# A change to a kernel

A Trainium2 kernel in raw Bass. Each change is traced through the code before it is run; then its result is given, and at the end why.

## The inputs

The reference program's inputs, by name, type and shape:

~~~text
L0_attn_x: float32 [8, 512, 128]
L0_attn_W_DKV: float32 [128, 32]
L0_attn_W_UK: float32 [32, 128]
L0_attn_W_UV: float32 [32, 128]
L0_attn_W_UQ: float32 [128, 128]
L0_attn_W_O: float32 [128, 128]
L0_ffn_w_gate: float32 [352, 128]
L0_ffn_w_up: float32 [352, 128]
L0_ffn_w_down: float32 [128, 352]
L1_attn_qkv_w: float32 [384, 128]
L1_attn_qkv_b: float32 [384]
L1_attn_out_w: float32 [128, 128]
L1_attn_out_b: float32 [128]
L1_attn_decay_alpha: float32 [16]
L1_ffn_Wg: float32 [128, 32]
L1_ffn_W1: float32 [32, 128, 128]
L1_ffn_b1: float32 [32, 128]
L1_ffn_W2: float32 [32, 128, 128]
L1_ffn_b2: float32 [32, 128]
~~~

## The kernel

This version passes the check below. Parts that the changes do not touch are left out, as marked.

~~~python
from contextlib import ExitStack
import numpy as np
import concourse.bass as bass
from concourse import mybir
F32 = mybir.dt.float32
BF16 = mybir.dt.bfloat16
I32 = mybir.dt.int32
ALU = mybir.AluOpType
ACT = mybir.ActivationFunctionType
AX = mybir.AxisListType.X
P = 128
D = 128
SEQS = 8
T = 512
NT = T // P
TILES = SEQS * NT
HEADS = 16
# ... lines 18 to 21 left out
BLK = 16
EXPERTS = 32
SLOT_TILES = 96
HALF = HEADS // 2
# ... lines 26 to 36 left out
PRODUCT_ROWS = len(Q_PARTS) * HD
BIAS_ROWS = NT * 2 * 3
MAX_ROW = PRODUCT_ROWS + BIAS_ROWS
ROWS = MAX_ROW + 3
# ... lines 41 to 43 left out
def score_units(layer):
    a, b = [], []
    if layer == 1:
        a = [(i, [2 * p, 2 * p + 1]) for p in range(HALF // 2) for i in range(NT)]
        b = [(kt, [h]) for kt in range(NT) for h in range(HALF)]
    else:
        for i in (3, 2, 1, 0):
            n = {3: 2, 2: 2, 1: 4, 0: 8}[i]
            a += [(i, list(range(h, h + n))) for h in range(0, HALF, n)]
        for kt in range(NT):
            n = {0: 1, 1: 1, 2: 2, 3: 4}[kt]
            b += [(kt, list(range(h, h + n))) for h in range(0, HALF, n)]
# ... lines 56 to 61 stand in the diff
    a, b = score_units(layer)
    out = []
    if k == 0:
        out += [("PJ", p) for p in projections(layer)]
    units_a = list(range(len(a))) if k < 2 * SEQS else []
    units_b = list(range(len(b))) if k >= 2 else []
    side = []
    if 1 <= k <= 2 * SEQS:
        side.append(("MT", 0))
    if k % 2 == 0 and k < 2 * SEQS:
        side.append(("V", 0))
    if layer == 0 and k >= 4 and k % 2 == 0:
        side += [("LS", 0), ("LN", 0)]
    if k % 2 == 0 and k // 2 + 1 < SEQS:
        side += [("PN", p) for p in projections(layer)]
    if k % 2 == 1 and k >= 3:
        side.append(("OT", 0))
# ... lines 79 to 81 left out
        side += [(what, e) for what in ("EX", "EH", "EY") for e in range(STEP_GROUPS)]
    if layer == 1 and k in (AFTER, AFTER + 1):
        side += [(what, b) for b in range(4 * (k - AFTER), 4 * (k - AFTER) + 4) for what in ("CT", "CB")]
    held = 4 if (k % 2 == 1 and k >= 3 and units_a) else 0
# ... lines 86 to 91 stand in the diff
        if s < len(body_a) and next_a <= s:
            out.append(("A", body_a[next_a]))
            next_a += 1
        if side and side[0] == ("EH", 1):
            out.append(side.pop(0))
            if next_a < len(body_a):
                out.append(("A", body_a[next_a]))
                next_a += 1
            out.append(side.pop(0))
# ... lines 101 to 114 stand in the diff
        if late_a:
            out.append(("A", late_a[0]))
            for n, item in enumerate(tail):
                out += [item, ("A", late_a[n + 1])]
# ... lines 119 to 122 left out
    if layer == 1 and k < 4:
        routed = []
        for item in out:
            routed.append(item)
# ... lines 127 to 131 left out
class Counts:
# ... lines 133 to 136 left out
        self.round = self.c[FIRST + ROUND_STEPS] - self.c[FIRST]
        assert self.c[AFTER] - self.c[FIRST] == ROUNDS * self.round
    def at(self, k, g):
        return self.c[k] + g * self.round if FIRST <= k < FIRST + ROUND_STEPS else self.c[k]
# ... lines 141 to 152 left out
        self.ctx = ExitStack()
    def sb(self, name, shape, dt=F32, ctx=None):
        return (ctx or self.ctx).enter_context(self.nc.sbuf_tensor(name, shape, dt))
    def pb(self, name, shape, dt=F32, ctx=None):
        return (ctx or self.ctx).enter_context(self.nc.psum_tensor(name, shape, dt))
    def sem(self, name, ctx=None):
        return (ctx or self.ctx).enter_context(self.nc.semaphore(name))
    def dram(self, name, shape, dt=F32):
        return self.nc.dram_tensor(name, shape, dt, kind="Internal").ap()
def load_constants(n, f):
    nc, I = n.nc, n.ins
# ... lines 164 to 170 left out
    n.zeros = n.sb("zeros", [P, T])
    n.ones_b = n.sb("ones_b", [P, P], BF16)
    n.upper = n.sb("upper", [P, P], BF16)
    n.xnT_dram = n.dram("xnT_dram", (SEQS, D, T))
# ... lines 175 to 178 left out
    n.xs_dram = n.dram("xs", (LOAD_TILES * P, D))
    n.ys_dram = n.dram("ys", (SLOT_TILES * P, D))
    n.xnT1_dram = n.dram("xnT1_dram", (SEQS, D, T))
    n.const_sem = n.sem("constants_loaded")
# ... lines 183 to 189 stand in the diff
    n.qrows = n.dram("qrows", (HEADS, BIAS_ROWS, T), BF16)
    A = HEADS + 1
    n.aw = {}
    n.aw_loaded = [n.sem(f"attention_weights_loaded{x}") for x in range(2)]
# ... lines 194 to 198 left out
    with ExitStack() as k, nc.Block() as block:
# ... lines 200 to 209 left out
        def _(act):
            act.wait_ge(v, 2)
            act.activation(e[:], neg[:], ACT.Exp).then_inc(a, 1)
# ... lines 213 to 215 left out
        def _(sp):
# ... lines 217 to 238 left out
        def _(pool):
# ... lines 240 to 243 left out
        def _(dve):
# ... lines 245 to 277 left out
def quant_scales(dve, ab, am, sc, rs, half, sem, base):
    dve.tensor_reduce(am, ab, AX, ALU.max).then_inc(sem, 1)
    dve.wait_ge(sem, base + 1)
    dve.tensor_scalar(sc, am, 1.0 / 6.0, 1e-12, ALU.mult, ALU.max).then_inc(sem, 1)
    dve.wait_ge(sem, base + 2)
    dve.tensor_scalar(half, sc, 0.5, None, ALU.mult).then_inc(sem, 1)
    dve.reciprocal(rs, sc).then_inc(sem, 1)
def quant_grid(dve, a, u, t, sem, base):
    quant_grid_first(dve, a, u, t, sem, base)
    quant_grid_middle(dve, a, u, t, sem, base)
    quant_grid_last(dve, a, u, t, sem, base)
def quant_grid_first(dve, a, u, t, sem, base):
    dve.tensor_scalar(u, a, 5.0, 2.0, ALU.is_gt, ALU.mult).then_inc(sem, 1)
    dve.tensor_scalar(t, a, MIDS_LOW[0], None, ALU.is_gt).then_inc(sem, 1)
    dve.wait_ge(sem, base + 1)
    dve.scalar_tensor_tensor(u, a, 3.5, u, ALU.is_gt, ALU.add).then_inc(sem, 1)
    dve.wait_ge(sem, base + 2)
    dve.scalar_tensor_tensor(t, a, MIDS_LOW[1], t, ALU.is_gt, ALU.add).then_inc(sem, 1)
def quant_grid_middle(dve, a, u, t, sem, base):
    dve.wait_ge(sem, base + 3)
    dve.scalar_tensor_tensor(u, a, 2.5, u, ALU.is_gt, ALU.add).then_inc(sem, 1)
    dve.wait_ge(sem, base + 4)
    dve.scalar_tensor_tensor(t, a, MIDS_LOW[2], t, ALU.is_gt, ALU.add).then_inc(sem, 1)
def quant_grid_last(dve, a, u, t, sem, base):
    dve.wait_ge(sem, base + 6)
    dve.scalar_tensor_tensor(t, a, MIDS_LOW[3], t, ALU.is_gt, ALU.add).then_inc(sem, 1)
    dve.wait_ge(sem, base + 7)
    dve.scalar_tensor_tensor(t, u, 2.0, t, ALU.mult, ALU.add).then_inc(sem, 1)
# ... lines 306 to 310 left out
def layernorm_stats(n, layer):
    nc = n.nc
    with ExitStack() as c:
# ... lines 314 to 319 left out
        with nc.Block() as block:
            @block.vector
            def _(dve):
# ... lines 323 to 328 left out
                dve.tensor_tensor(n.mean[:], st[:, :, 1], st[:, :, 4], ALU.add).then_inc(s, 1)
                dve.tensor_tensor(dm[:], st[:, :, 1], st[:, :, 4], ALU.subtract).then_inc(s, 1)
                dve.tensor_tensor(m2[:], st[:, :, 2], st[:, :, 5], ALU.add).then_inc(s, 1)
# ... lines 332 to 335 left out
                dve.scalar_tensor_tensor(m2[:], dm[:], float(P // 4), m2[:], ALU.mult, ALU.add).then_inc(s, 1)
                dve.wait_ge(s, v + 6)
                dve.tensor_scalar(m2[:], m2[:], 1.0 / D, EPS, ALU.mult, ALU.add).then_inc(s, 1)
# ... lines 339 to 342 left out
            def _(act):
                act.wait_ge(s, TILES + 7)
                act.activation(sd[:], m2[:], ACT.Sqrt).then_inc(s_sd, 1)
def prepare_ffn_weights(n, c):
    nc, I = n.nc, n.ins
    W = 2 * FFC * D + FF
    n.wguT = n.sb("wguT", [P, 2 * FF], ctx=c)
    n.wdT = n.sb("wdT", [P, FFC, D], ctx=c)
    with ExitStack() as k:
# ... lines 352 to 356 left out
        am, sc, rs, hs = (n.sb(f"w_{x}", [P, W // BLK], ctx=k) for x in ("am", "sc", "rs", "hs"))
# ... lines 358 to 362 left out
        with nc.Block() as block:
            @block.scalar
            def _(act):
# ... lines 366 to 368 left out
                act.activation(n.wguT[:, 0:FF], ps[:, 0, 0:FF], ACT.Copy).then_inc(kept, 1)
                act.activation(n.wguT[:, FF:2 * FF], ps[:, 1, 0:FF], ACT.Copy).then_inc(kept, 1)
                act.wait_ge(turned, 3)
                act.activation(n.wdT[:, 0:2, :], ps[:, 2, 0:2 * D].rearrange("p (c d) -> p c d", c=2),
                               ACT.Copy).then_inc(kept, 1)
# ... lines 374 to 376 left out
            def _(dve):
# ... lines 378 to 382 left out
            def _(pool):
# ... lines 384 to 391 left out
            def _(pe):
# ... lines 393 to 410 left out
    for it in (-2, -1, 0, 1):
        iteration(it, 0)
    with engine.Fori(0, 2) as g:
        for it in (2, 3):
            iteration(it, g)
    for it in range(6, SEQS + 1):
        iteration(it, 0)
def ffn(n):
    nc = n.nc
    HW = NT * FF
    with ExitStack() as c:
# ... lines 422 to 441 left out
        S = {x: n.sem("ffn_" + x, c) for x in (
            "normed", "xn_turned", "xn_kept", "x_split", "x_scaled", "x_div", "x_grid", "x_q",
            "xq_turned", "xq_kept", "gate_up", "silu", "h_ready", "h_split", "h_scaled", "h_div",
            "h_grid", "h_q", "hq_turned", "hq_kept", "down", "added")}
# ... lines 446 to 448 left out
        with nc.Block() as block:
            @block.sync
            def _(sp):
# ... lines 452 to 466 left out
            def _(dve):
# ... lines 468 to 513 left out
                def s10(b, p):
                    dve.wait_ge(S["down"], b + 1)
                    xv = n.x[:, bass.ds(b * NT, NT), :]
                    dve.tensor_tensor(xv, ps_d[:], xv, ALU.add).then_inc(S["added"], 1)
                run_ffn_steps(dve, [(1, s3), (0, s6), (2, s1), (0, s8), (0, s8_middle), (-1, s10), (1, s5),
                                    (0, s8_last), (1, s5_rest)])
                dve.wait_ge(S["added"], SEQS)
            @block.scalar
            def _(act):
# ... lines 523 to 529 left out
                def a1_rest(b, p):
# ... lines 531 to 533 left out
                    act.activation(xnT[:, p, :], ps_n[:], ACT.Copy).then_inc(S["xn_kept"], 1)
                def a5(b, p):
# ... lines 536 to 538 left out
                    act.activation(xqT[:], ps_x[:], ACT.Copy).then_inc(S["xq_kept"], 1)
# ... lines 540 to 553 left out
                def a10(b, p):
                    for q in range(FFC):
# ... lines 556 to 559 left out
                        act.activation(hqT[0:r, q, :], ps_h[0:r, :], ACT.Copy).then_inc(S["hq_kept"], 1)
                run_ffn_steps(act, [(0, a6), (-1, a10), (2, a1), (2, a1_rest), (1, a5)])
            @block.gpsimd
            def _(pool):
# ... lines 564 to 571 left out
                def scale(w, b, p):
                    pool.wait_ge(S[w + "_grid"], GRID_INC * (b + 1))
                    v = blocks(buf[w + "t"][:, p])
                    pool.tensor_tensor(v, v, bc(buf[w + "hs"][:, p], BLK), ALU.mult).then_inc(S[w + "_q"], 1)
# ... lines 576 to 583 left out
            def _(pe):
# ... lines 585 to 625 left out
def allocate_attention_weights(n, c, layer):
    rows = {"q": P, "k": P, "v": P, "o": P, "bv": 1, "bo": 1, "dkv": P, "bq": P, "bqs": P, "bk": P}
# ... lines 628 to 631 left out
    I, a = n.ins, n.aw[layer]
# ... lines 633 to 649 left out
def prepare_values(n):
    n.V = n.sb("V", [P, 2, NT, 4, 4, 32])
    zeroed, ones = n.sem("V_zeroed"), n.sem("V_ones")
    with n.nc.Block() as block:
        @block.vector
        def _(dve):
            dve.memset(n.V[:], 0.0).then_inc(zeroed, 1)
            dve.wait_ge(zeroed, 1)
            for r in range(4):
                col = 16 * (1 - r // 2) + r % 2
                for p in range(2):
                    dve.memset(n.V[:, p, :, r, :, col], 1.0).then_inc(ones, 1)
            dve.wait_ge(ones, 8)
def attention(n, layer):
    nc, I = n.nc, n.ins
    with ExitStack() as c:
        L = f"a{layer}_"
        wq, wk, wv, wo, bk, bqs, bv, bo, wdkv = (n.aw[layer].get(x) for x in ("q", "k", "v", "o", "bk", "bqs", "bv", "bo", "dkv"))
        ckv = n.sb(L + "ckv", [LATENT, 2, T], ctx=c) if layer == 0 else None
        Q, K, V = n.Q, n.K, n.V
        xnT = n.sb(L + "xnT", [P, 2, T], ctx=c)
# ... lines 671 to 679 stand in the diff
        ONT = n.sb(L + "ONT", [P, T], ctx=c)
        psA = n.pb(L + "psA", [P, 2, 2, T], ctx=c)
        psB = n.pb(L + "psB", [P, 2, T], ctx=c)
        psO = n.pb(L + "psO", [P, T], ctx=c)
        psM = n.pb(L + "psM", [P, T], ctx=c)
        scr = n.dram(L + "stack", (2, 2, HEADS, PRODUCT_ROWS, T), BF16)
        a_ready = n.sem(L + "scores_for_max_ready", c)
        a_free = n.sem(L + "maxima_taken", c)
        b_ready = n.sem(L + "scores_for_exp_ready", c)
        p_ready = n.sem(L + "exp_ready", c)
        pv_done = n.sem(L + "pv_done", c)
        misc_ready = n.sem(L + "misc_ready", c)
        misc_free = n.sem(L + "misc_read", c)
        o_copied = n.sem(L + "outputs_copied", c)
        den_ready = n.sem(L + "den_ready", c)
        split_step = n.sem(L + "split_step", c)
        parts_ready = n.sem(L + "parts_ready", c)
        parts_written = n.sem(L + "parts_written", c)
        xnT_loaded = [n.sem(L + f"xnT_loaded{p}", c) for p in range(2)]
        stack_loaded = [n.sem(L + f"stack_loaded{s}", c) for s in range(4)]
        max_ready = n.sem(L + "max_parts_ready", c)
        max_loaded = [n.sem(L + f"max_loaded{s}", c) for s in range(4)]
        if layer == 0:
# ... lines 703 to 706 left out
            ln_step, sd_ready, xn_ready, xnT1_stored, eyes = (
                n.sem(x, c) for x in ("ln_step", "sd_ready", "xn_ready", "xnT1_stored", "alpha_eyes"))
            bias_rows = n.sem("bias_rows_loaded", c)
            bias_scaled, xn_copied = n.sem("bias_scaled", c), n.sem("xn_copied", c)
# ... lines 711 to 720 stand in the diff
        def misc_index(k, g, pos):
            return nM.at(k, g) + sum(x[0] in MISC for x in scripts[k][:pos])
        def loads(hb, g):
            return hb // 4 + 1 + g
        if layer == 1:
# ... lines 726 to 734 left out
            E = EXPERTS
# ... lines 736 to 744 left out
            hot0, hot1, count = (n.slots_flat[:, tail + j * TILES * E // 2:tail + (j + 1) * TILES * E // 2].bitcast(BF16)
# ... lines 746 to 755 left out
            placed = n.sem("slots_filled", c)
            xs_loaded = [n.sem(f"slots_loaded{e}", c) for e in range(G3)]
            w_loaded = [n.sem(f"expert_loaded{e}", c) for e in range(G3)]
            ys_stored = [n.sem(f"results_stored{e}", c) for e in range(G3)]
            gathered = [n.sem(f"gathered{q}", c) for q in range(4)]
            added = n.sem("choices_added", c)
            out_stored = n.sem("out_stored", c)
# ... lines 763 to 768 stand in the diff
            @block.sync
            def _(sp):
                def load_xnT(b, p):
                    sp.dma_start(xnT[:, p, :], xnT_dram[bass.ds(b, 1)].rearrange("o d t -> d (o t)")
                                 ).then_inc(xnT_loaded[p], 16)
                def write_parts(k, g, p, last):
                    q_done = nQK.at(k, g) + (2 if k == 0 and p == 1 else 0) + 2
                    copies = [(s, r, part) for s, which in enumerate((Q_PARTS, K_PARTS)) for r, part in enumerate(which)]
                    if not last:
                        sp.wait_ge(parts_ready, q_done)
                    for s, r, part in (copies[-1:] if last else copies[:-1]):
                        sp.dma_start(scr[p, s, :, r * HD:(r + 1) * HD, :], parts[:, s, part, :]).then_inc(parts_written, 16)
                    if not last:
                        return
                    sp.wait_ge(parts_written, 16 * 12 * (q_done // 2) if isinstance(q_done, int)
                               else 16 * 12 * (nQK.at(k, 0) // 2 + 1) + 16 * 12 * (nQK.round // 2) * g)
                def write_first(which):
                    sp.wait_ge(parts_ready, which + 1)
                    for r, part in enumerate((Q_PARTS, K_PARTS)[which]):
                        sp.dma_start(scr[0, which, :, r * HD:(r + 1) * HD, :], parts[:, which, part, :]).then_inc(parts_written, 16)
# ... lines 789 to 804 left out
                def step(k, g):
                    if k == 0:
                        load_xnT(1, 1)
                    for pos, (what, arg) in enumerate(scripts[k]):
# ... lines 809 to 817 left out
                        elif what == "MT":
                            sp.wait_ge(max_ready, nMT.at(k, g) + 1)
                            for s in range(3):
                                sp.dma_start(Q[MAX_ROW + s:MAX_ROW + s + 1, (k - 1) % 4],
                                             mparts[:, (k - 1) % 2, s, :]).then_inc(max_loaded[(k - 1) % 4], 16)
                            if k % 2 == 0 and k // 2 + 1 < SEQS:
                                load_xnT(k // 2 + 1 + 2 * g, (k // 2 + 1) % 2)
                        elif what == "EY":
                            group = STEP_GROUPS * (k - FIRST) + arg + STEP_GROUPS * ROUND_STEPS * g
                            sp.wait_ge(misc_free, misc_index(k, g, pos) + 1)
# ... lines 828 to 831 left out
                        elif what == "XT":
                            sp.wait_ge(misc_free, misc_index(k, g, pos) + 1)
                            sp.dma_start(n.xnT1_dram[bass.ds(ln_sequence(k, g), 1)].rearrange("o d t -> d (o t)"),
                                         xnT1[:]).then_inc(xnT1_stored, 16)
                    if k + 2 < 2 * SEQS:
                        if k >= 2:
                            sp.wait_ge(b_ready, nB.at(k, g) + len(units_b))
# ... lines 839 to 843 left out
                    if layer == 0 and k >= AFTER:
                        slot = (k - 2) % 4
                        sp.wait_ge(b_ready, nB.at(k, g) + len(units_b))
# ... lines 847 to 860 left out
                if layer == 0:
                    sp.wait_ge(xnT1_stored, 16 * SEQS)
                    sp.wait_ge(bias_rows, 16 * 4)
                    sp.wait_ge(n.aw_loaded[1], 16 * 23)
                else:
                    sp.wait_ge(misc_free, nM.at(STEPS, 0))
                    store_x(SEQS - 1, SEQS)
                    sp.wait_ge(out_stored, 16 * SEQS)
            @block.tensor
            def _(pe):
                def step(k, g):
                    t = k % 2
                    for pos, (what, arg) in enumerate(scripts[k]):
# ... lines 874 to 901 left out
                        elif what == "MT":
                            pe.wait_ge(a_free, nA.at(k, g))
# ... lines 904 to 948 left out
                        elif what == "A":
                            i, heads = units_a[arg]
# ... lines 951 to 964 left out
                        elif what == "B":
                            kt, heads = units_b[arg]
                            u = nB.at(k, g) + arg
# ... lines 968 to 970 left out
                            if nB.c[k] + arg >= 2:
                                pe.wait_ge(p_ready, u - 1)
                            q0 = 0 if layer == 1 else kt * P
                            w = T - q0
                            for x, h in enumerate(heads):
                                o = psB[:, arg % 2, x * w:(x + 1) * w]
                                pe.matmul(o, K[:, slot, h, kt * P:(kt + 1) * P], Q[:, slot, h, q0:T],
                                          start=True, stop=False)
# ... lines 979 to 998 stand in the diff
                            for i in range(NT):
                                m = pe.transpose(psM[:, i * P:(i + 1) * P], Ob[:, arg, i * P:(i + 1) * P], n.ident[:])
                            m.then_inc(misc_ready, 1)
                        elif what == "ONT":
                            for i in range(NT):
                                m = pe.transpose(psM[:, i * P:(i + 1) * P], ON[:, i, :], n.ident[:])
                            m.then_inc(misc_ready, 1)
                        elif what == "WO":
                            for i in range(NT):
                                o = psM[:, i * D:(i + 1) * D]
# ... lines 1009 to 1020 left out
            def _(act):
                def project(k, g, pos, b, arg):
                    idx = misc_index(k, g, pos)
                    act.wait_ge(misc_ready, idx + 1)
                    if arg == "C":
                        act.activation(ckv[:, b % 2, :], psM[0:LATENT, :], ACT.Copy).then_inc(misc_free, 1)
                        return
                    s = "QK".index(arg)
                    done = nQK.at(k, g) + (2 if what_is(k, pos) == "PN" and k == 0 else 0)
                    if not (isinstance(done, int) and done == 0):
                        act.wait_ge(parts_ready, done)
# ... lines 1032 to 1036 left out
                    f = ACT.Copy if layer == 0 else ACT.Identity
                    act.activation(qkf[:, s, :], psM[:], f, bias=bias, scale=scale)
                    act.activation(parts[:, s, 0, :], psM[:], f, bias=bias, scale=scale).then_inc(misc_free, 1)
                def what_is(k, pos):
                    return scripts[k][pos][0]
                def step(k, g):
                    for pos, (what, arg) in enumerate(scripts[k]):
                        if what in ("PJ", "PN"):
                            project(k, g, pos, 0 if what == "PJ" else k // 2 + 1, arg)
                        elif what == "MT":
                            act.wait_ge(misc_ready, misc_index(k, g, pos) + 1)
                            if k > 1:
                                act.wait_ge(max_ready, nMT.at(k, g))
# ... lines 1050 to 1067 stand in the diff
                            act.wait_ge(ln_step, 12 * b + 11)
                            act.activation(sd[:], m2[:], ACT.Sqrt).then_inc(sd_ready, 1)
                        elif what == "XT":
                            act.wait_ge(misc_ready, misc_index(k, g, pos) + 1)
                            if k > 4:
                                act.wait_ge(xnT1_stored, 16 * ln_sequence(k, g))
                            act.activation(xnT1[:], psM[:], ACT.Copy).then_inc(misc_free, 1)
                        elif what == "R" and arg == 0:
                            act.wait_ge(shifted, 1)
                            act.activation(pr, pr, ACT.Exp).then_inc(acted, 1)
                        elif what == "R" and arg == 6:
                            act.wait_ge(gap_ready, 1)
                            act.activation(small[:, 6, :], small[:, 6, :], ACT.Exp).then_inc(acted, 1)
                        elif what == "CT":
# ... lines 1082 to 1084 left out
                            act.wait_ge(misc_ready, misc_index(k, g, pos) + 1)
                            act.activation(ct, psM[0:E, :], ACT.Copy).then_inc(misc_free, 1)
                        elif what == "EH":
                            act.wait_ge(misc_ready, misc_index(k, g, pos) + 1)
# ... lines 1089 to 1092 left out
                        elif what == "ONT":
                            act.wait_ge(misc_ready, misc_index(k, g, pos) + 1)
                            act.activation(ONT[:], psM[:], ACT.Copy).then_inc(misc_free, 1)
                run_steps(act, step)
                if layer == 0:
                    act.wait_ge(n.aw_loaded[1], 16 * 23)
                    act.activation(n.aw[1]["bqs"][:], n.aw[1]["bq"][:], ACT.Copy, scale=SCALE).then_inc(bias_scaled, 1)
                    act.wait_ge(bias_scaled, 1)
            @block.vector
            def _(dve):
# ... lines 1103 to 1189 left out
                def add_choices(t):
                    dve.wait_ge(gathered[t // 4 % 4], 128 * (t // 16 + 1))
                    for j in range(2):
                        if j:
                            dve.wait_ge(added, 2 * t + 1)
                        dve.scalar_tensor_tensor(n.x[:, t, :], got[:, t % 16, j, :], n.weights[:, j, t:t + 1],
                                                 n.x[:, t, :], ALU.mult, ALU.add).then_inc(added, 1)
                def step(k, g):
                    for pos, (what, arg) in enumerate(scripts[k]):
                        if what == "A":
                            i, heads = units_a[arg]
                            par = (nA.c[k] + arg) % 2
                            w = T if layer == 1 else (i + 1) * P
                            if arg == 0 and k >= 2:
                                dve.wait_ge(misc_ready, nM.at(k, g))
                            dve.wait_ge(a_ready, nA.at(k, g) + arg + 1)
# ... lines 1206 to 1209 left out
                            if layer == 1 and k == AFTER + 1:
                                if arg == 0:
                                    dve.wait_ge(misc_free, nM.at(k, 0))
                                add_choices(arg)
                        elif what == "LS":
                            b = ln_sequence(k, g)
                            base = 12 * b
                            if isinstance(b, int):
                                dve.wait_ge(misc_free, misc_index(k, g, pos))
# ... lines 1219 to 1221 left out
                            dve.wait_ge(ln_step, base + 4)
                            dve.tensor_tensor(mean[:], stats[:, :, 1], stats[:, :, 4], ALU.add).then_inc(ln_step, 1)
                            dve.tensor_tensor(dm[:], stats[:, :, 1], stats[:, :, 4], ALU.subtract).then_inc(ln_step, 1)
                            dve.tensor_tensor(m2[:], stats[:, :, 2], stats[:, :, 5], ALU.add).then_inc(ln_step, 1)
                            dve.wait_ge(ln_step, base + 7)
                            dve.tensor_scalar(mean[:], mean[:], 0.5, None, ALU.mult).then_inc(ln_step, 1)
                            dve.tensor_tensor(dm[:], dm[:], dm[:], ALU.mult).then_inc(ln_step, 1)
                            dve.wait_ge(ln_step, base + 9)
                            dve.scalar_tensor_tensor(m2[:], dm[:], float(P // 4), m2[:], ALU.mult, ALU.add).then_inc(ln_step, 1)
                            dve.wait_ge(ln_step, base + 10)
                            dve.tensor_scalar(m2[:], m2[:], 1.0 / D, EPS, ALU.mult, ALU.add).then_inc(ln_step, 1)
                        elif what == "LN":
# ... lines 1234 to 1237 left out
                            if k > 4:
                                dve.wait_ge(xn_copied, b)
# ... lines 1240 to 1245 left out
                        elif what == "LG":
                            dve.wait_ge(misc_ready, misc_index(k, g, pos) + 1)
# ... lines 1248 to 1252 left out
                        elif what in ("RS", "RC"):
                            dve.wait_ge(misc_ready, misc_index(k, g, pos) + 1)
                            dst = sums[0] if what == "RS" else before
                            dve.tensor_copy(dst[:, arg * TILES // 2:(arg + 1) * TILES // 2, :],
                                            psM[:].rearrange("p (t e) -> p t e", e=E)).then_inc(misc_free, 1)
                        elif what == "CB":
                            dve.wait_ge(misc_ready, misc_index(k, g, pos) + 1)
                            xv = n.x[:, arg * NT:(arg + 1) * NT, :]
                            dve.tensor_tensor(xv, psM[:].rearrange("p (i d) -> p i d", d=D), xv, ALU.add).then_inc(misc_free, 1)
                        elif what == "EX":
                            dve.wait_ge(misc_ready, misc_index(k, g, pos) + 1)
                            dve.tensor_copy(xT[:, arg], psM[:]).then_inc(misc_free, 1)
                        elif what == "EY":
                            dve.wait_ge(misc_ready, misc_index(k, g, pos) + 1)
                            dve.tensor_copy(ys[:, arg].rearrange("p t d -> p (t d)"), psM[:]).then_inc(misc_free, 1)
# ... lines 1268 to 1274 stand in the diff
                            m.then_inc(misc_free, 1)
                        elif what == "OT":
                            dve.wait_ge(misc_ready, misc_index(k, g, pos) + 1)
                            o = psM[:].rearrange("p (m w) -> p m w", w=32)
                            den, val = 16 * (1 - arg), 16 * arg
                            dve.reciprocal(rden[:, arg], o[:, :, den:den + 2]).then_inc(den_ready, 1)
                            dve.wait_ge(den_ready, nOT.at(k, g) + arg + 1)
# ... lines 1282 to 1287 left out
                        elif what == "WO":
                            dve.wait_ge(misc_ready, misc_index(k, g, pos) + 1)
# ... lines 1290 to 1293 left out
                            dve.tensor_tensor(xv, psM[:].rearrange("p (i d) -> p i d", i=NT), xv, ALU.add).then_inc(misc_free, 1)
                    if layer == 1 and k == 16:
                        dve.wait_ge(misc_free, nM.at(k, 0))
# ... lines 1297 to 1299 left out
                dve.wait_ge(misc_free, nM.at(STEPS, 0))
            @block.gpsimd
            def _(pool):
                nS = Counts([3 * sum((x[0] in ("PJ", "PN") and x[1] != "C") or x[0] == "MT" for x in scripts[k])
# ... lines 1304 to 1310 left out
                def gather(t0):
                    for t in range(t0, t0 + 16):
                        if t >= 16 and t % 4 == 0:
                            pool.wait_ge(added, 2 * (t - 12))
                        for j in range(2):
                            pool.indirect_dma_start(
# ... lines 1317 to 1326 stand in the diff
                    count = 0
# ... lines 1328 to 1347 stand in the diff
                        pool.wait_ge(xn_copied, SEQS)
                        for x in range(3):
                            m = pool.tensor_tensor(
                                n.alpha_eye[:, :, x, :], n.ident[:].unsqueeze(1).broadcast_to([P, HEADS, P]),
                                n.alpha_parts[:, x, 1:].unsqueeze(2).broadcast_to([P, HEADS, P]), ALU.mult)
                        m.then_inc(eyes, 1)
# ... lines 1354 to 1359 stand in the diff
                    elif layer == 1 and k in (AFTER, AFTER + 1):
                        if k == AFTER:
                            for e in range(STEP_GROUPS):
# ... lines 1363 to 1368 stand in the diff
    n = Net(nc, ins, out)
    with n.ctx:
        n.mean = n.sb("mean", [P, TILES])
# ... lines 1372 to 1390 left out
def const_arrays():
    i = np.arange(P)
    rows = np.zeros((ROWS - PRODUCT_ROWS, T), np.float32)
    t = np.arange(T)
    for kt in range(NT):
# ... lines 1396 to 1401 left out
    for kt in range(NT):
# ... lines 1403 to 1436 left out
~~~

## The check

Each version is built for the chip and then run in the instruction-level simulator with its race detector on. The run must end, and the outputs must be finite and agree with the reference within bounds. A version can fail by a data race, a semaphore race, a deadlock, NaN or inf, wrong values, a read of memory that it has not written, or a refusal by the build. The simulator fills memory that was never written with NaN and refuses most reads of bytes that still belong to an earlier tile.

## Change 1, to the kernel above

~~~diff
--- before.py
+++ after.py
@@ -56,6 +56,19 @@
     return a, b
 STEPS = 2 * SEQS + 2
 PV_LAG = 2
+RING = 8
+MAX_AT = 96
+def value_groups(layer):
+    units = score_units(layer)[1]
+    groups, heads = [], 4
+    for m, (kt, hs) in enumerate(units):
+        if heads == 4:
+            groups.append([])
+            heads = 0
+        groups[-1].append(m)
+        heads += len(hs)
+    assert heads == 4
+    return groups
 def projections(layer):
     return ["C", "Q", "K"] if layer == 0 else ["Q", "K"]
 def script(layer, k):
@@ -86,6 +99,8 @@
     body_a = units_a[:len(units_a) - held]
     late_a = units_a[len(units_a) - held:]
     done_b = 0
+    groups = value_groups(layer) if units_b else []
+    due = 0
     n_slots = max(len(body_a), 1)
     next_a = 0
     for s in range(n_slots):
@@ -101,14 +116,15 @@
         upto = len(units_b) * (s + 1) // n_slots
         while done_b < upto:
             out.append(("B", done_b))
-            if done_b >= PV_LAG:
-                out.append(("PV", done_b - PV_LAG))
+            if due < len(groups) and done_b >= groups[due][-1] + PV_LAG:
+                out.append(("PV", due))
+                due += 1
             done_b += 1
         if side and side[0] != ("EH", 1) and (s % 2 == 1 or (len(side) > (n_slots - s) // 2 and s)):
             out.append(side.pop(0))
     out += side
     if units_b:
-        out += [("PV", m) for m in range(len(units_b) - PV_LAG, len(units_b))]
+        out += [("PV", m) for m in range(due, len(groups))]
         out.append(("OC", 0))
     if k % 2 == 1 and k >= 3:
         tail = [("OT", 1), ("ONT", 0), ("WO", 0)]
@@ -183,7 +199,9 @@
     n.x_sem = n.sem("x_loaded")
     n.memset_sem = n.sem("ones_set")
     n.Q = n.sb("Q", [ROWS, 4, HALF, T], BF16)
-    n.K = n.sb("K", [ROWS, 4, HALF, T], BF16)
+    n.K_all = n.sb("K", [P, 4, HALF, T], BF16)
+    n.K = n.K_all[0:ROWS]
+    n.negmax = n.K_all[MAX_AT:MAX_AT + HALF]
     n.k_const = n.sem("key_rows_loaded")
     n.q_zeroed = n.sem("query_rows_zeroed")
     x_v = I["L0_attn_x"].rearrange("b (i p) d -> p (b i) d", p=P)
@@ -671,9 +689,9 @@
         qkf = n.sb(L + "qkf", [P, 2, T], ctx=c)
         parts = n.sb(L + "parts", [P, 2, 3, T], BF16, ctx=c)
         maxes = n.sb(L + "maxes", [P, 2, NT, HALF], ctx=c)
-        nm = n.sb(L + "nm", [HALF, T], ctx=c)
-        mparts = n.sb(L + "mparts", [HALF, 2, 3, T], BF16, ctx=c)
-        Pt = n.sb(L + "Pt", [P, 4, T], ctx=c)
+        nm = n.negmax[:, 0, 0:2, :].rearrange("p a t -> p (a t)").bitcast(F32)
+        mparts = n.negmax[:, 1:3, 0:3, :]
+        Pt = n.sb(L + "Pt", [P, RING, T], ctx=c)
         Ob = n.sb(L + "Ob", [P, 2, T], ctx=c)
         rden = n.sb(L + "rden", [P, 2, 4 * NT, 2], ctx=c)
         ON = n.sb(L + "ON", [P, NT, D], ctx=c)
@@ -711,10 +729,14 @@
         xnT_dram = n.xnT_dram if layer == 0 else n.xnT1_dram
         xn_all = n.slots_flat[:, 0:TILES * D].rearrange("p (t d) -> p t d", d=D)
         units_a, units_b = score_units(layer)
+        groups = value_groups(layer)
+        group_of = [j for j, units in enumerate(groups) for _ in units]
         scripts = [script(layer, k) for k in range(STEPS)]
         def counts(*kinds):
             return Counts([sum(x[0] in kinds for x in scripts[k]) for k in range(STEPS)])
         nA, nB, nM, nO = counts("A"), counts("B"), counts(*MISC), counts("OC")
+        nPV = counts("PV")
+        assert nB.round % RING == 0
         nMT = counts("MT")
         nQK = Counts([sum(x[0] in ("PJ", "PN") and x[1] != "C" for x in scripts[k]) for k in range(STEPS)])
         nOT = counts("OT")
@@ -763,6 +785,8 @@
             out_v = n.out.rearrange("b (i p) d -> p (b i) d", p=P)
         def ln_sequence(k, g):
             return (k - 4) // 2 + 2 * g if k % 2 == 0 else SEQS - 1
+        def ln_done(k, g):
+            return (k - 3) // 2 + 2 * g
         def expert_round(k, g):
             return k - FIRST + 1 + ROUND_STEPS * g
         with nc.Block() as block:
@@ -979,20 +1003,20 @@
                                 m = diagonal(pe, o[:, kt * P - q0:(kt + 1) * P - q0], HALF * t + h, n.mask_k, 3)
                             m.then_inc(b_ready, 1)
                         elif what == "PV":
-                            kt, heads = units_b[arg]
-                            u = nB.at(k, g) + arg
                             if arg == 0 and nO.c[k]:
                                 pe.wait_ge(o_copied, nO.at(k, g))
-                            pe.wait_ge(p_ready, u + 1)
-                            q0 = 0 if layer == 1 else kt * P
-                            w = T - q0
+                            pe.wait_ge(p_ready, nB.at(k, g) + groups[arg][-1] + 1)
                             b = (k - 2) // 2
-                            for x, h in enumerate(heads):
-                                r, j = (HALF * t + h) // 4, h % 4
-                                m = pe.matmul(psO[32 * j:32 * (j + 1), q0:T], V[:, b % 2, kt, r, j, :],
-                                              Pt[:, (nB.c[k] + arg) % 4, x * w:(x + 1) * w],
-                                              start=(kt == 0 and h < 4), stop=(kt == NT - 1 and h >= 4),
-                                              skip_group_check=True)
+                            for unit in groups[arg]:
+                                kt, heads = units_b[unit]
+                                q0 = 0 if layer == 1 else kt * P
+                                w = T - q0
+                                for x, h in enumerate(heads):
+                                    r, j = (HALF * t + h) // 4, h % 4
+                                    m = pe.matmul(psO[32 * j:32 * (j + 1), q0:T], V[:, b % 2, kt, r, j, :],
+                                                  Pt[:, (nB.c[k] + unit) % RING, x * w:(x + 1) * w],
+                                                  start=(kt == 0 and h < 4), stop=(kt == NT - 1 and h >= 4),
+                                                  skip_group_check=True)
                             m.then_inc(pv_done, 1)
                         elif what == "OT":
                             pe.wait_ge(o_copied, nO.at(k, g) + arg)
@@ -1050,18 +1074,20 @@
                             if k > 2:
                                 hb = k - 3
                                 act.wait_ge(max_loaded[hb % 4], 48 * loads(hb, g))
-                            act.activation(nm[:], psM[0:HALF, :], ACT.Copy)
+                            act.activation(nm, psM[0:HALF, :], ACT.Copy)
                             act.activation(mparts[:, (k - 1) % 2, 0, :], psM[0:HALF, :], ACT.Copy).then_inc(misc_free, 1)
                         elif what == "B":
                             kt, heads = units_b[arg]
                             u = nB.at(k, g) + arg
                             w = len(heads) * (T if layer == 1 else T - kt * P)
                             act.wait_ge(b_ready, u + 1)
-                            if nB.c[k] + arg >= 4:
-                                act.wait_ge(pv_done, u - 3)
-                            act.activation(Pt[:, (nB.c[k] + arg) % 4, 0:w], psB[:, arg % 2, 0:w], ACT.Exp).then_inc(p_ready, 1)
+                            if nB.c[k] + arg >= RING:
+                                behind = arg - RING
+                                act.wait_ge(pv_done, nPV.at(k, g) + group_of[behind] + 1 -
+                                            (len(groups) if behind < 0 else 0))
+                            act.activation(Pt[:, (nB.c[k] + arg) % RING, 0:w], psB[:, arg % 2, 0:w], ACT.Exp).then_inc(p_ready, 1)
                         elif what == "OC":
-                            act.wait_ge(pv_done, nB.at(k, g) + len(units_b))
+                            act.wait_ge(pv_done, nPV.at(k, g) + len(groups))
                             act.activation(Ob[:, k % 2, :], psO[:], ACT.Copy).then_inc(o_copied, 1)
                         elif what == "LS":
                             b = ln_sequence(k, g)
@@ -1268,7 +1294,7 @@
                         elif what == "V":
                             dve.wait_ge(misc_ready, misc_index(k, g, pos) + 1)
                             if k > 2:
-                                dve.wait_ge(pv_done, nB.at(k, g))
+                                dve.wait_ge(pv_done, nPV.at(k, g))
                             src = psM[:].rearrange("p (i r j d) -> p i r j d", i=NT, r=4, j=4)
                             for r in range(4):
                                 m = dve.tensor_copy(V[:, (k // 2) % 2, :, r, :, HD * r:HD * (r + 1)], src[:, :, r])
@@ -1317,10 +1343,10 @@
                                 out=got[:, t % 16, j, :], out_offset=None, in_=n.ys_dram,
                                 in_offset=bass.IndirectOffsetOnAxis(ap=n.slots[:, j, t:t + 1], axis=0)
                             ).then_inc(gathered[t // 4 % 4], 16)
-                def split(f, parts3, base, done):
+                def split(f, parts3, zeros, base, done):
                     pool.tensor_tensor(f, f, parts3[0], ALU.subtract).then_inc(split_step, 1)
                     pool.wait_ge(split_step, base + 1)
-                    pool.tensor_tensor(parts3[1], f, n.zeros[0:f.shape[0], :], ALU.add).then_inc(split_step, 1)
+                    pool.tensor_tensor(parts3[1], f, zeros, ALU.add).then_inc(split_step, 1)
                     pool.wait_ge(split_step, base + 2)
                     pool.tensor_tensor(parts3[2], f, parts3[1], ALU.subtract).then_inc(done, 1)
                 def step(k, g):
@@ -1328,20 +1354,28 @@
                     for pos, (what, arg) in enumerate(scripts[k]):
                         base = (nS.at(k, g) // 3 * 2 if isinstance(nS.at(k, g), int)
                                 else nS.at(k, 0) // 3 * 2 + nS.round // 3 * 2 * g)
+                        rows = [x for x in scripts[k][:pos] if x[0] == "MT" or x[0] in ("PJ", "PN") and x[1] != "C"]
                         if what in ("PJ", "PN") and arg != "C":
                             pool.wait_ge(misc_free, misc_index(k, g, pos) + 1)
+                            if k >= 1:
+                                pool.wait_ge(max_ready, nMT.at(k, g) + sum(x[0] == "MT" for x in rows))
                             s = "QK".index(arg)
-                            split(qkf[:, s, :], [parts[:, s, x, :] for x in range(3)], base + 2 * count, parts_ready)
+                            split(qkf[:, s, :], [parts[:, s, x, :] for x in range(3)], n.zeros[:], base + 2 * count, parts_ready)
                             count += 1
                         elif what == "MT":
                             pool.wait_ge(misc_free, misc_index(k, g, pos) + 1)
-                            split(nm[:], [mparts[:, (k - 1) % 2, x, :] for x in range(3)], base + 2 * count, max_ready)
+                            pool.wait_ge(parts_ready, nQK.at(k, g) + sum(x[0] != "MT" for x in rows))
+                            if layer == 0 and k > 4:
+                                pool.wait_ge(xn_copied, ln_done(k, g))
+                            split(nm, [mparts[:, (k - 1) % 2, x, :] for x in range(3)], n.zeros[MAX_AT:MAX_AT + HALF, :], base + 2 * count, max_ready)
                             count += 1
                             if layer == 1 and k in (4, 5):
+                                pool.wait_ge(max_ready, nMT.at(k, g) + 1)
                                 scatter(16 * k - 56, 16 * k - 48)
                         elif what == "LN":
                             b = ln_sequence(k, g)
                             pool.wait_ge(xn_ready, b + 1)
+                            pool.wait_ge(max_ready, nMT.at(k, g) + sum(x[0] == "MT" for x in rows))
                             pool.tensor_tensor(xn_all[:, bass.ds(b * NT, NT), :], xn1[:],
                                                n.zeros[:].rearrange("p (i d) -> p i d", d=D), ALU.add).then_inc(xn_copied, 1)
                     if layer == 0 and k == STEPS - 1:
@@ -1354,6 +1388,7 @@
                         pool.wait_ge(eyes, 1)
                     if layer == 1 and k == 3:
                         pool.wait_ge(slots_ready, 1)
+                        pool.wait_ge(max_ready, nMT.at(k + 1, g))
                         scatter(0, 8)
                     elif layer == 1 and k == 4:
                         scatter(16, 24)
@@ -1363,6 +1398,7 @@
                                 pool.wait_ge(ys_stored[e], 16 * len(EXPERT_STEPS))
                                 pool.wait_ge(xs_loaded[e], 16 * (len(EXPERT_STEPS) + 1))
                                 pool.wait_ge(w_loaded[e], 16 * GROUP * (len(EXPERT_STEPS) + 1))
+                        pool.wait_ge(max_ready, min(nMT.at(k + 1, g), 2 * SEQS))
                         gather(16 * (k - AFTER))
                 run_steps(pool, step)
 def program(nc, ins, out):
~~~

### Trace

1. The hunks in order.
   - `value_groups` and `RING = 8`, `MAX_AT = 96`: new grouping of exp units.
   - `script`: one `PV` per group, paced by `due`; the tail drains `range(due, len(groups))`.
   - `n.K` becomes a view of `K_all` on all 128 partitions; `n.negmax` is partitions 96 to 103 of it.
   - `nm` and `mparts` become views of `negmax`; `Pt` goes from 4 to 8 slots.
   - New `groups`, `group_of`, `nPV` and an assert; new `ln_done`.
   - PE `PV`: loops over a group's units, one `pv_done` per group.
   - ACT `B`, `OC` and DVE `V`: waits on `pv_done` recounted.
   - Pool: `split` takes `zeros`; new waits on `max_ready`, `parts_ready`, `xn_copied` before splits, `LN`, scatter and gather.

2. Groups. Layer 0 has 8, 8, 4 and 2 units with 1, 1, 2 and 4 heads, 22 in all. Starting with `heads = 4` opens a group at once; groups are [0-3], [4-7], [8-11], [12-15], [16,17], [18,19], [20], [21], so 8. Layer 1 has 32 units of one head and 8 groups of four. `assert heads == 4` holds in both. A group never mixes kt values.

3. Ring assert. `ln_sequence` advances by `2*g` with a sequence every two steps, so a round is four steps: 88 units in layer 0 and 128 in layer 1. Both divide by 8, so `(nB.c[k] + arg) % RING` names the same slot in each round.

4. Can `Pt` be overwritten before its values are used? ACT for unit u waits on the group of u-8. Layer 0, k=2, unit 8: `group_of[0]` = 0, wait 1. Unit 20: unit 12 is in group 3, wait 4. For k=3, `nB.c` = 22, unit 0 uses slot 6; `behind` = -8 and `group_of[-8]` is unit 14, group 3: wait 8 + 3 + 1 - 8 = 4. Unit 14 used slot 14 % 8 = 6, the same slot. Unit 7 at k=3: `group_of[-1]` = 7, wait 8; unit 21 had slot 5, and 29 % 8 = 5. Unit 8 at k=3 gives 8 + 0 + 1 = 9. In layer 1, unit 31 waits for the group of 23, `nPV` + 6. The counts match the slots.

5. Does that wait deadlock with PE? `PV` of a group is issued after B number last+2. Unit u needs a group whose last unit is at most u-8+3, issued after B(u-3), thus before B(u). Layer 0, unit 20: group 3 ends at 15 and is issued after B 17. Group 4 comes after B 19, group 5 after B 21, groups 6 and 7 in the drain. Only one group can be emitted per unit, but no two groups fall due at the same `done_b`, so none lags. PE's `PV` waits for `groups[arg][-1] + 1` exps, while B(last+2) has already waited for `u - 1`, which is the same count. No cycle.

6. Accumulation. Order of matmuls into psO is still by unit then head. `start` is set for kt 0 and h<4: j = 0 to 3, one per 32-partition quadrant. By the Trainium skill's PSUM page the clear covers the bank only in the written quadrants, so the four starts do not clear each other; h 4 to 7 at kt 0 add. One increment on the last matmul covers the group, since the TensorE page of the Trainium skill has matmuls complete in program order.

7. `OC` waits `nPV + 8`; `V` at k>2 waits for all groups before step k. `V[(k//2)%2]` was last read for b = k//2 - 2, in steps k-2 and k-1; covered. The next step's first group still waits `o_copied`.

8. Are the new views free bytes? `ROWS` is `PRODUCT_ROWS + 24 + 3`. `write_parts` counts 12 copies for Q and K together, so 6 parts each; V's `HD * r` in a 32-wide column gives HD = 8. PRODUCT_ROWS = 48 and ROWS = 75, below 96. `nm` takes slot 0, heads 0 and 1: 1024 bf16 = 512 fp32, contiguous, aligned. `mparts` takes slots 1 and 2, heads 0 to 2. They are disjoint, and K matmuls name only partitions 0 to 74.

9. Who writes them before reads? ACT writes `nm` and part 0 from `psM[0:HALF]` before `misc_free`; Pool waits on it and writes parts 1 and 2 before `max_ready`; the DMA waits for that. ACT's rewrite waits `max_ready` for `nm` and `max_loaded` of k-3 for the `mparts` half. Across layers the bytes are now shared, but each layer's attention is its own `nc.Block`. Whether every last layer-0 load is awaited is in a left-out part of `B`; its consumer must hold `max_loaded` to read Q's rows.

10. Operand legality. ACT reads PSUM from partition 0 and writes SBUF from 96, a quadrant start. Pool's operands are all on 96 to 103, including `n.zeros[MAX_AT:MAX_AT + HALF, :]`, which is [8, 512] like `nm`; zeros is [128, 512], used whole elsewhere. `tensor_tensor` keeps every access inside Q7 core 6. The two-quadrant hang rule concerns VectorE and does not arise here.

11. Space. `Pt` adds 4 x 2048 = 8192 bytes per partition. `nm` gave back 2048 and `mparts` 2 x 3 x 1024 = 6144, reserved on all partitions before. K already cost its bytes on all 128. Net change is 0.

12. Do the Pool waits name reachable counts? The Trainium skill says consecutive Pool instructions do not order the eight cores, so these waits drain earlier Pool work. `MT` waits `nQK.at + earlier PJ/PN`, all made by earlier Pool splits. `PN` and `LN` wait `nMT.at + earlier MT`, likewise. At layer 0, `ln_done`: k=5 gives 1 (LN of k=4); k=6 gives 1, with MT first in `side`, ahead of that step's LN; k=7 gives 2; k=16 gives 6, LNs of 4 to 14. In the loop, 2g per round matches two LNs per round.

13. Scatter at k=3 waits `nMT.at(4)` = 3, reached in that step. At k=4 and 5 the wait is on the split just issued. Gather: steps `AFTER` and `AFTER + 1` each include one MT, so `nMT.at(k+1)` is already issued. Could `split_step` be met by another split's increment? Each split waits for its own second increment before its third instruction, so no earlier increment is left in flight.

14. View type. `n.K` is now an access pattern instead of a handle; the file slices patterns the same way in `xn_all[:, bass.ds(...), :]`. Left-out uses of `n.K` are not visible. The script lines left out after `routed` cannot be checked against fewer `PV` items either.

15. Weighing. No fault was met. The riskiest new access is ACT's exp into an 8-slot `Pt` across a step boundary; the line `(len(groups) if behind < 0 else 0)` closes it with the right count. Next is the shared `K_all`, closed by ROWS = 75 below `MAX_AT = 96`. The forecast is a pass, with some doubt left for the unseen lines.

Verdict before the run: it passes the check (chance of passing: 83 in 100).

### Result

The version failed with a data race.

~~~text
RaceCondition: Serialization hazard (Pool instruction with Q7 core 6 reading SBUF partitions 96-111 then Pool instruction with Q7 core 0 reading SBUF partitions 96-111): the earlier instruction completes at semaphore $211 >= 256 and engine Pool has only waited for $211 >= 0 when the current instruction issues; two Q7 cores both reading, or both writing, the same 16 SBUF partitions at the same time can corrupt data and hang the Pool engine (seen on trn2 hardware). Make the Pool engine wait for the earlier instruction's completion before it issues the current one.
Earlier instruction:
I-17140 :  PL DMACopy out=[dt.float32@xs_set:[[128, 13824], [1, 128]]] in=[dt.float32@slots_flat_set+896:[[6156, 128], [1, 128]], dt.int32@slots_set+39:[[64, 128], [1, 1]], R[Pool_last_index_17138]] queue=qPoolDynamic mode=Copy oob_is_err=True cce_op=AluOpType.bypass single_packet=False ant_dge_precooked=False  update:S[slots_filled]+=16
Current instruction:
I-17143 :  PL TensorTensor wait:S[a1_parts_ready]>=6 out=[dt.float32@K_set+786432:[[8192, 8], [1, 512]]] in=[dt.float32@K_set+786432:[[8192, 8], [1, 512]], dt.bfloat16@K_set+1581056:[[16384, 8], [1, 512]]] op=AluOpType.subtract  update:S[a1_split_step]++1
~~~

## Trying a fix

The earlier instruction is the last copy of `scatter(0, 8)`, issued at k=3: eight tiles and two choices, 16 copies, so `slots_filled` reaches 256. It reads partitions 96-111 on core 6. The current one is the first subtract of `split` for `MT` at k=4. `MAX_AT = 96` moved `nm` there, and cores count from the operand's start partition, so core 0 serves 96-111; step 10's core 6 is wrong. The change waits for narrow work before indirect copies, but its wait before `split` names only `parts_ready` and, in layer 0, `xn_copied`. A repair must drain the copies before each narrow split: 256, 768 and 1024 on `placed`. The same slip follows `gather` at `AFTER`, where each `gathered` semaphore owes 128, and at `AFTER + 1`, 256. Waiting in `MT` spares wide splits.

~~~diff
--- before.py
+++ after.py
@@ -1368,4 +1368,9 @@
                             if layer == 0 and k > 4:
                                 pool.wait_ge(xn_copied, ln_done(k, g))
+                            if layer == 1 and k > 3:
+                                pool.wait_ge(placed, min(256 + 512 * (k - 4), 1024))
+                            if layer == 1 and k > AFTER:
+                                for loaded in gathered:
+                                    pool.wait_ge(loaded, 128 * (k - AFTER))
                             split(nm, [mparts[:, (k - 1) % 2, x, :] for x in range(3)], n.zeros[MAX_AT:MAX_AT + HALF, :], base + 2 * count, max_ready)
                             count += 1
~~~

`placed` stands at 256 before `MT` of k=4, at 768 before k=5 and at 1024 afterwards, so each wait counts every copy issued and nothing later. Each `gathered` semaphore takes four tiles by two copies per call, giving 128 and 256. All counted copies precede the waits in Pool's own order, so no cycle appears. The risks are the left-out body of `scatter`, whose later calls are taken to be like the first, and a further fault later in layer 1. Chance of passing: 85 in 100.

The patched version passed the check.

The pass confirms that the waits on `placed` and `gathered` cure the hazard in the simulator; it was not run on a chip, and no run tested the `gathered` waits alone. The counts 768 and 1024 rest on the left-out body of `scatter`. Narrow splits give up their overlap with the indirect copies. "Waiting in `MT` spares wide splits" is false at k=4 and k=6: `side` puts `MT` before the `PN` items, so their splits wait too.

## Why change 1 failed

The message's rule decides: two Q7 cores may not both read, or both write, the same 16 partitions in two Pool instructions unless Pool has waited for the first instruction. The Trainium skill's GPSIMD page adds that consecutive Pool instructions are no barrier between cores. Before the change `nm` and `mparts` started at partition 0, so one core served a given block in both instructions and took them in order. A chip is at risk too: the message reports corruption and hangs seen on trn2.

The trace in hindsight. Step 10 went wrong first: it says `tensor_tensor` "keeps every access inside Q7 core 6", which took the map of 16k to 16k+15 as fixed to the partition. Steps 12 and 13 then asked of the Pool waits only whether their counts are reached and whether increments mix. They read the `max_ready` wait as enough for `scatter(0, 8)`, without asking what makes the next split wait for that scatter.

The printed `MT` branch answers it: before its split Pool waits on `misc_free`, `parts_ready` and, in layer 0, `xn_copied`, and never on `slots_filled`. The clue was the diff's own pattern: waits in both directions between splits and `LN`, but only one for the scatter. The same one-way order followed the later scatters and both gathers before the next `MT`; the patched version adds waits there too. The ring, group and space counts recount correctly.

To carry over. When a change moves a Pool operand to a different start partition, recount which Q7 core serves each 16-partition block. Where a different core can read the same block in another Pool instruction, or write it in both, look for a completion wait or an explicit drain between the two, whichever comes first; indirect DMAs and their offset reads are included.
